# A change to a kernel

A Trainium2 kernel in raw Bass. Each change is traced through the code before it is run; then its result is given, and at the end why.

## The inputs

The reference program's inputs, by name, type and shape:

~~~text
x: float32 [64, 128, 256]
ctx_768: float32 [64, 128, 192]
L0_xattn_w_q: float32 [256, 1024]
L0_xattn_w_k: float32 [192, 1024]
L0_xattn_w_v: float32 [192, 1024]
L0_xattn_w_o: float32 [1024, 256]
L0_xattn_b_o: float32 [256]
L0_ffn_gate: float32 [256, 8]
L0_ffn_W1: float32 [8, 256, 512]
L0_ffn_b1: float32 [8, 512]
L0_ffn_W2: float32 [8, 512, 256]
L0_ffn_b2: float32 [8, 256]
~~~

## The kernel

This version passes the check below. Parts that the changes do not touch are left out, as marked.

~~~python
from contextlib import ExitStack
import numpy as np
import concourse.bass as bass
from concourse import mybir
F32, F32R, I32, BF16 = mybir.dt.float32, mybir.dt.float32r, mybir.dt.int32, mybir.dt.bfloat16
ALU = mybir.AluOpType
ACT = mybir.ActivationFunctionType
AX = mybir.AxisListType
P = 128
HEAD = 64
EPS_LN = 1e-5
GUARD = 1e-12
TOP = 2
BIG = float(1 << 17)
EARLIER, PREV, CUR, NEXT = "earlier", "prev", "cur", "next"
class Signal:
    def __init__(self, sem, events, pairs):
        self.sem, self.events, self.pairs = sem, events, pairs
    def present(self, it):
        last = {EARLIER: self.pairs + 1, PREV: self.pairs, CUR: self.pairs - 1, NEXT: self.pairs - 2}
        first = {EARLIER: 2, PREV: 1, CUR: 0, NEXT: -1}
        return [name for name, of in self.events if first[of] <= it <= last[of]]
    def before(self, it):
        return sum(len(self.present(j)) for j in range(-1, it))
    def at(self, it, name):
        if isinstance(it, int):
            here = self.present(it)
# ... lines 28 to 30 left out
def wait(engine, signal, it, name, back=0):
    value = signal.at(it, name)
    if isinstance(value, int):
        value -= back
        if value > 0:
            engine.wait_ge(signal.sem, value)
    else:
        engine.wait_ge(signal.sem, value - back)
def program(nc, x, ctx, w_q, w_k, w_v, w_o, b_o, gate, W1, b1, W2, b2, out):
    tokens, D = x.shape
    C = ctx.shape[1]
    INNER = w_q.shape[1]
    HEADS = INNER // HEAD
    E, _, H = W1.shape
    PAIRS = tokens // (2 * P)
    HALF = HEADS // 2
    CHUNKS = INNER // P
    SCALE = HEAD ** -0.5
    DC = D // P
# ... lines 50 to 58 stand in the diff
        [("q10", CUR), ("k10", CUR)],
        [("v01", CUR), ("o1", PREV), ("f0", EARLIER), ("f1", EARLIER)],
        [("q11", CUR), ("k11", CUR), ("v10", CUR)],
        [("v11", CUR), ("t0", NEXT), ("t1", NEXT)],
        [("y0", PREV), ("y1", PREV), ("q00", NEXT)],
        [("k00", NEXT), ("q01", NEXT), ("l0", PREV)],
        [("k01", NEXT)],
    ]
    A_EVENTS = [e for slot in A_SLOTS for e in slot]
    A_BANKS = 3
    assert len(A_EVENTS) % A_BANKS == 0
# ... lines 70 to 75 left out
    with ex:
        def sem(name):
            return ex.enter_context(nc.semaphore(name))
        def signal(name, events):
            return Signal(sem(name), events, PAIRS)
        psum = [ex.enter_context(nc.psum_tensor(f"bank_{n}", [P, 512], F32))
                for n in ("a0", "a1", "a2", "s0", "s1", "t0", "t1", "v")]
        bank_a, bank_s, bank_t, bank_v = psum[0:3], psum[3:5], psum[5:7], psum[7]
        def sb_in(stack):
            return lambda name, shape, dt=F32: stack.enter_context(nc.sbuf_tensor(name, shape, dt))
        keep = sb_in(ex)
        ident = keep("ident", [P, P])
        before = keep("before", [P, E, E])
        run = keep("run", [P, E])
        region0 = keep("region0", [P, E])
        RAWS = 5
        UNIT = 1024
        STEPS = 4
        SPARE = STEPS * 2 * ROW - 2 * UNIT
# ... lines 95 to 102 left out
        stage_in = [sem(f"stage_in{n}") for n in range(RAWS)]
        const = sem("constants")
        made = sem("made")
        with ExitStack() as a:
# ... lines 107 to 110 left out
            after = sb("after", [P, E, E])
# ... lines 112 to 120 left out
            wk2 = sb("wk2", [P, INNER], F32R)
            wv2 = sb("wv2", [P, INNER], F32R)
# ... lines 123 to 127 left out
            xt = [sb(f"xt_{s}", [P, DC + 2, 2 * P], F32R) for s in "hl"]
# ... lines 129 to 217 left out
            def _(sp):
                def load_x(it):
                    row = (it + 1) * (2 * P)
                    src = x[bass.ds(row, 2 * P), :].rearrange("(b p) d -> p b d", p=P)
                    sp.dma_start(xin[:, :, :], src).then_inc(x_in, 16)
                    cs = ctx[bass.ds(row, 2 * P), :].rearrange("(b p) d -> p b d", p=P)
                    sp.dma_start(cin[:, :, 0:C], cs).then_inc(c_in, 16)
                    sp.dma_start(cin[:, :, C:2 * P], cs[:, :, P:C]).then_inc(c_in, 16)
                load_x(-1)
                for n, (sources, hi, _) in enumerate(WEIGHTS):
                    rows_each = P // len(sources)
                    for k, src in enumerate(sources):
                        sp.dma_start(raw_of(n, hi)[k * rows_each:(k + 1) * rows_each], src).then_inc(w_raw[n], 16)
                sp.dma_start(bo[:, :], b_o.rearrange("(o d) -> o d", o=1).to_broadcast([P, D])).then_inc(const, 16)
                sp.dma_start(gate_sb[:, :, :], gate.rearrange("(c p) e -> p c e", p=P)).then_inc(const, 16)
                sp.wait_ge(made, 19)
                sp.dma_start(out[tokens:tokens + TILE, :].rearrange("(b p) d -> p b d", p=P),
                             pad[:, :, 0:D]).then_inc(x1_out, 16)
                def body(it):
                    if has(it, NEXT) and not (isinstance(it, int) and it < 0):
                        wait(sp, ln1_step, it - 1, "ln1")
                        wait(sp, a_full, it - 1, "q00")
                        load_x(it)
                    if has(it, PREV):
                        wait(sp, a_done, it, "o1")
                        dst = out[bass.ds((it - 1) * (2 * P), 2 * P), :].rearrange("(b p) d -> p b d", p=P)
                        sp.dma_start(dst, x1[:, :, :]).then_inc(x1_out, 16)
                    if has(it, CUR):
                        src = x[bass.ds(it * (2 * P), 2 * P), :].rearrange("(b p) d -> p b d", p=P)
                        sp.dma_start(xres[:, :, :], src).then_inc(r_in, 16)
                body(-1)
                body(0)
                for n, (src, dst, parts) in enumerate(STAGED[:RAWS]):
                    sp.wait_ge(w_lo, n + 1)
                    sp.dma_start(staged(n, parts), src).then_inc(stage_in[n], 16)
# ... lines 253 to 258 left out
                sp.wait_ge(x1_out, 16 * (PAIRS + 1))
            @block.gpsimd
            def _(pool):
# ... lines 262 to 272 left out
                pool.iota(token_id[:, :], [[P, 2]], base=0, channel_multiplier=1,
                          allow_small_or_imprecise_dtypes=True).then_inc(made, 1)
                pool.iota(pad[:, :, ROW - 1], [[P, 2]], base=tokens, channel_multiplier=1,
                          allow_small_or_imprecise_dtypes=True).then_inc(made, 1)
                pool.iota(run[:, :], [[REGION, E]], base=0, channel_multiplier=0,
                          allow_small_or_imprecise_dtypes=True).then_inc(made, 1)
                pool.iota(region0[:, :], [[REGION, E]], base=0, channel_multiplier=0,
                          allow_small_or_imprecise_dtypes=True).then_inc(made, 1)
                pool.wait_ge(made, 15)
                pool.affine_select(out=ident[:, :], in_=ident[:, :], compare_op=ALU.not_equal, fill=1.0,
                                   base=0, pattern=[[-1, P]], channel_multiplier=1).then_inc(made, 1)
                pool.affine_select(out=upper[:, :], in_=upper[:, :], compare_op=ALU.is_ge, fill=1.0,
                                   base=0, pattern=[[-1, P]], channel_multiplier=1).then_inc(made, 1)
                pool.affine_select(out=before[:, :, :], in_=before[:, :, :], compare_op=ALU.is_ge, fill=1.0,
                                   base=0, pattern=[[-1, E], [1, E]], channel_multiplier=0).then_inc(made, 1)
                pool.affine_select(out=after[:, :, :], in_=after[:, :, :], compare_op=ALU.is_ge, fill=1.0,
                                   base=0, pattern=[[1, E], [-1, E]], channel_multiplier=0).then_inc(made, 1)
                pool.wait_ge(made, 19)
                def rstd_of(it, k):
# ... lines 292 to 295 left out
                    pool.tensor_tensor(shifted[:, k, :], mean_var[:, k, :, 1], eps[:, :],
                                       ALU.add).then_inc(pool_step.sem, 1)
# ... lines 298 to 300 left out
                def norm(it, n):
                    wait(pool, s_inv, it + 1 if n == 7 else it, f"u{n}")
                    pool.tensor_tensor(prob[:, n % 4, :, :], prob[:, n % 4, :, :], wide(inv[:, n % 4, :], P),
                                       ALU.mult).then_inc(s_norm.sem, 1)
                def body(it):
                    for n in range(8):
                        if n == 2 and has(it, NEXT):
                            rstd_of(it, 0)
                            if isinstance(it, int) and it == -1:
                                zero_keys()
                                pool.wait_ge(const, 32)
                        if n == 3 and has(it, PREV):
                            rstd_of(it, 1)
                        if n == 1 and has(it, EARLIER):
                            wait(pool, dve_step, it - 1, "ln2")
                            pool.wait_ge(sent, (it - 2) * 64 + 16)
                            for k in range(2):
                                pool.tensor_tensor(rows[:, :, k, 0:D], xn2[:, :, :], wide(ones[:, :], D),
                                                   ALU.mult).then_inc(pool_step.sem, 1)
                            pool.tensor_tensor(rows[:, :, :, D + 1], wide(token_id[:, :], 2), wide(ones[:, :], 2),
                                               ALU.mult).then_inc(pool_step.sem, 1)
                            wait(pool, pool_step, it, "ids")
                            pool.tensor_tensor(token_id[:, :], token_id[:, :], step_id[:, :],
                                               ALU.add).then_inc(pool_step.sem, 1)
                        if has(it, CUR):
                            norm(it, n)
                        if n == 6 and has(it, EARLIER):
                            wait(pool, route_step, it, "slot_b")
                            wait(pool, pool_step, it, "next_id")
                            pool.tensor_tensor(spare[:, 1:2], spare[:, 0:1], spare[:, 0:1],
                                               ALU.mult).then_inc(routed.sem, 1)
                        if n in (6, 7) and has(it, EARLIER):
                            for k in range(2):
                                pool.indirect_dma_start(
                                    lists, bass.IndirectOffsetOnAxis(ap=slot[:, k, n - 6:n - 5], axis=0),
                                    rows[:, n - 6, k, :], None).then_inc(sent, 16)
                    if has(it, CUR):
                        pool.wait_ge(r_in, (it + 1) * 16)
                        pool.tensor_tensor(xres[:, :, :], xres[:, :, :],
                                           bo[:, :].rearrange("p (o d) -> p o d", o=1).to_broadcast([P, 2, D]),
                                           ALU.add).then_inc(pool_step.sem, 1)
# ... lines 342 to 351 left out
                pool.wait_ge(sent, 64 * PAIRS + 16)
            @block.scalar
            def _(act):
                def prepare(first, last):
                    for n in range(first, last):
                        sources, hi, _ = WEIGHTS[n]
                        act.wait_ge(w_raw[n], 16 * len(sources))
                        act.activation(hi, raw_of(n, hi), ACT.Copy).then_inc(w_hi, 1)
                def copy_t(it, name, n):
                    wait(act, t_full, it, name)
                    act.activation(probt[:, n % 2, :, :], bank_t[n % 2][:, :].rearrange("p (h q) -> p h q", h=4),
                                   ACT.Copy).then_inc(t_copy.sem, 1)
# ... lines 364 to 387 left out
                def hi_out(it, name, n):
                    wait(act, v_full, it, name)
                    c = 4 * (n // 4) + 2 * (n % 2)
                    act.activation(ot[0][:, (n % 4) // 2, c:c + 2, :],
                                   bank_v[:, 0:2 * P].rearrange("p (c q) -> p c q", c=2), ACT.Copy).then_inc(v_hi.sem, 1)
                def body(it):
                    for n in range(8):
                        if isinstance(it, int) and (it, n) in WHEN:
                            prepare(*WHEN[it, n])
                        late, of = LATE[n]
                        if has(it, of):
                            copy_t(it, late, (n - 2) % 8)
                        if has(it, CUR):
                            exps(it, n)
                        for name, o in A_SLOTS[n]:
                            if (name, o) in HI_EVENTS and has(it, o):
                                hi_part(it, name)
                        if has(it, of):
                            hi_out(it, late, (n - 2) % 8)
                        if n == 7 and has(it, PREV):
                            wait(act, dve_step, it, "g_dif")
                            act.activation(g_exp[:, :, :], g_dif[:, :, :], ACT.Exp).then_inc(g_exps.sem, 1)
                iterations(act, body)
            @block.vector
            def _(dve):
# ... lines 413 to 432 left out
                def second_part(it, name):
# ... lines 434 to 466 left out
                    elif k == 0:
                        base = run[:, :].rearrange("p (o e) -> p o e", o=1).to_broadcast([P, 2, E])
# ... lines 469 to 499 left out
                def gate_top(it):
                    wait(dve, g_exps, it - 1, "g_exp")
                    dve.tensor_reduce(g_sum[:, :], g_exp[:, :, :], AX.X, ALU.add).then_inc(routes, 1)
# ... lines 503 to 505 left out
                    dve.tensor_tensor(g_raw[:, :, :], g_exp[:, :, :], wide(g_inv[:, :], E), ALU.mult).then_inc(routes, 1)
# ... lines 507 to 519 left out
                    dve.tensor_tensor(flat(g_gem[:, :, :, :]), flat(g_ge[:, :, :, :]), both(before), ALU.mult).then_inc(routes, 1)
                    wait(dve, route_step, it, "g_gt")
                    dve.tensor_tensor(flat(g_gtm[:, :, :, :]), flat(g_gt[:, :, :, :]), both(after), ALU.mult).then_inc(routes, 1)
                    wait(dve, route_step, it, "g_gtm")
                    dve.tensor_tensor(flat(g_cmp[:, :, :, :]), flat(g_gem[:, :, :, :]), flat(g_gtm[:, :, :, :]),
                                      ALU.add).then_inc(routes, 1)
                    wait(dve, route_step, it, "g_cmp")
                    dve.tensor_reduce(g_rank[:, :, :], g_cmp[:, :, :, :], AX.X, ALU.add).then_inc(routes, 1)
                    wait(dve, route_step, it, "g_rank")
                    dve.tensor_scalar(g_mask[:, :, :], g_rank[:, :, :], float(TOP), None, ALU.is_lt).then_inc(routes, 1)
                def gate_weights(it):
                    wait(dve, route_step, it, "g_mask")
                    dve.tensor_tensor(g_sel[:, :, :], g_mask[:, :, :], g_raw[:, :, :], ALU.mult).then_inc(routes, 1)
                    wait(dve, route_step, it, "g_sel")
                    dve.tensor_reduce(g_ssum[:, :], g_sel[:, :, :], AX.X, ALU.add).then_inc(routes, 1)
# ... lines 535 to 539 left out
                    dve.tensor_tensor(g_w[:, :, :], g_sel[:, :, :], wide(g_sinv[:, :], E), ALU.mult).then_inc(routes, 1)
                def slots_of(it):
                    wait(dve, a_done, it, "f0")
                    dve.tensor_tensor(p_hi[:, :, :], p_pos[:, :, :], g_mask[:, :, :], ALU.mult).then_inc(routes, 1)
                    dve.scalar_tensor_tensor(p_lo[:, :, :], p_pos[:, :, :], -BIG, g_mask[:, :, :],
                                             ALU.add, ALU.mult).then_inc(routes, 1)
# ... lines 546 to 553 left out
                    dve.tensor_tensor(p_wa[:, :, :], p_ea[:, :, :], g_w[:, :, :], ALU.mult).then_inc(routes, 1)
                    dve.tensor_tensor(p_wb[:, :, :], p_eb[:, :, :], g_w[:, :, :], ALU.mult).then_inc(routes, 1)
                    wait(dve, route_step, it, "p_wb")
                    wait(dve, pool_step, it, "ids")
                    dve.tensor_reduce(rows[:, :, 0, D:D + 1], p_wa[:, :, :], AX.X, ALU.add).then_inc(routes, 1)
                    dve.tensor_reduce(rows[:, :, 1, D:D + 1], p_wb[:, :, :], AX.X, ALU.add).then_inc(routes, 1)
                    dve.tensor_scalar(slot[:, 0, :], p_a[:, :], BIG, None, ALU.add).then_inc(routes, 1)
                    dve.tensor_copy(slot[:, 1, :], p_b[:, :]).then_inc(routes, 1)
                def body(it):
# ... lines 563 to 611 left out
            def _(pe):
# ... lines 613 to 633 left out
                def values(it, name, n):
# ... lines 635 to 644 left out
                    for h in range(4):
                        head = 4 * (n % 2) + h
                        side = slice((h % 2) * HEAD, (h % 2 + 1) * HEAD)
                        last = pe.matmul(bank_v[side, (h // 2) * P:(h // 2 + 1) * P],
                                         vv[:, g, b, head * HEAD:(head + 1) * HEAD], probt[:, n % 2, h, :],
                                         start=True, stop=True, skip_group_check=True)
                    last.then_inc(v_full.sem, 1)
                def product(it, name):
                    dst = a_bank(it, name)
                    kind, k = name[0], int(name[-1])
                    wait(pe, a_done, it, name, A_BANKS)
                    if kind == "t":
                        wait(pe, ln1_step, it, "ln1")
                        pe.wait_ge(c_in, (it + 2) * 32)
                        for c in range(DC):
                            pe.transpose(dst[:, c * P:(c + 1) * P], xn[:, k, c * P:(c + 1) * P], ident[:, :])
                        for c in range(2):
                            last = pe.transpose(dst[:, (DC + c) * P:(DC + c + 1) * P],
                                                cin[:, k, c * P:(c + 1) * P], ident[:, :])
                    elif kind == "q":
                        g = int(name[1])
                        if k == 0:
                            wait(pe, a_done, it if g == 0 else it - 1, "t1" if g == 0 else "q00")
                        for j in range(2):
                            col = slice((4 * g + 2 * k + j) * P, (4 * g + 2 * k + j + 1) * P)
                            for c in range(DC):
                                last = three(dst[:, j * 2 * P:(j + 1) * 2 * P], [wq[s][:, c, col] for s in range(2)],
                                             [xt[s][:, c, :] for s in range(2)], c == 0, c == DC - 1)
                    elif kind == "k":
                        g = int(name[1])
# ... lines 675 to 681 stand in the diff
                    elif kind == "v":
# ... lines 683 to 689 stand in the diff
                    elif kind == "o":
                        wait(pe, v_lo, it, "u5" if k == 0 else "u7")
                        for c in range(CHUNKS):
                            last = three(dst[:, 0:D], [ot[s][:, k, c, :] for s in range(2)],
                                         [wo[s][:, c, :] for s in range(2)], c == 0, c == CHUNKS - 1)
                    elif kind == "y":
                        wait(pe, dve_step, it, "ln2")
                        for c in range(DC):
                            last = pe.transpose(dst[:, c * P:(c + 1) * P], xn2[:, k, c * P:(c + 1) * P], ident[:, :])
                    elif kind == "l":
                        wait(pe, a_done, it, "y1")
                        for b in range(2):
                            for c in range(DC):
                                last = pe.matmul(dst[:, b * E:(b + 1) * E], yt[:, b, c, :], gate_sb[:, c, :],
                                                 start=c == 0, stop=c == DC - 1)
                    elif k == 0:
                        wait(pe, route_step, it, "g_mask")
                        pe.matmul(dst[:, 0:2 * E], upper[:, :], g_mask[:, :, :].rearrange("p b e -> p (b e)"),
                                  start=True, stop=False, skip_group_check=True)
                        last = pe.matmul(dst[:, E:2 * E], all_ones[:, :], g_mask[:, 0, :], start=False, stop=True,
                                         skip_group_check=True)
                    else:
                        for b in range(2):
                            last = pe.matmul(dst[:, 0:E], all_ones[:, :], g_mask[:, b, :], start=b == 0, stop=b == 1)
                    last.then_inc(a_full.sem, 1)
                def body(it):
                    for n in range(8):
                        if isinstance(it, int) and it == -1 and n == 5:
                            pe.wait_ge(w_lo, Q_READY)
                        if isinstance(it, int) and it == -1 and n == 6:
                            pe.wait_ge(w_lo, K_READY)
                        if isinstance(it, int) and it == 0 and n == 0:
                            pe.wait_ge(w_lo, V_READY)
                            pe.wait_ge(zeroed, 4)
                        if isinstance(it, int) and it == 1 and n == 0:
                            pe.wait_ge(w_lo, NW)
                            pe.wait_ge(const, 32)
                        late, of = LATE[n]
                        if has(it, of):
                            transposes(it, late, (n - 2) % 8)
                        if has(it, CUR):
                            scores(it, n)
                        for name, o in A_SLOTS[n]:
                            if has(it, o):
                                product(it, name)
                        if has(it, of):
                            values(it, late, (n - 2) % 8)
                pe.wait_ge(made, 19)
                iterations(pe, body)
# ... lines 739 to 745 stand in the diff
            b1t = sb("b1t", [P, E * HC])
            b2_all = sb("b2_all", [P, E * D])
            one = lambda name, *shape, dt=F32: sb(name, [1, *shape], dt)
            count = one("count", E)
            up_i, tiles_i = one("up_i", E, dt=I32), one("tiles_i", E, dt=I32)
            tiles_f, ahead, upto, jump = one("tiles_f", E), one("ahead", E), one("upto", E), one("jump", E)
            ahead_m = one("ahead_m", E, E)
            tile_no = one("tile_no", TILES)
            past = one("past", TILES, E)
            expert_f, offset_f, row_f, row_c = (one("expert_f", TILES), one("offset_f", TILES),
                                                one("row_f", TILES), one("row_c", TILES))
# ... lines 757 to 762 stand in the diff
                names = "abc"[:len(shape)]
                return view.rearrange(f"p ({' '.join(names)}) -> p {' '.join(names)}", **dict(zip(names, shape)))
            hid = in_stage(0, HC, TILE)
            xs = in_stage(UNIT, STEPS, 2, ROW)
            ysum = in_stage(UNIT + STEPS * 2 * ROW, STEPS, 2, D)
            tag = sb("tag", [P, STEPS, 2])
            number = sb("number", [P, STEPS, 2], I32)
            turn = sb("turn", [P, 2])
            xst = [sb(f"xst_{s}", [P, 2, DC, TILE], F32R) for s in "hl"]
            hidt = [sb(f"hidt_{s}", [P, 2, HC, TILE], F32R) for s in "hl"]
            wst = [[sb(f"wst_{h}{k}", [P, SPAN], F32R)[:, :] for k in range(2)] for h in "hl"]
            bst = sb("bst", [P, 2, HC])
            bank_x, bank_h, bank_y = psum[0:2], [psum[2:4], psum[4:6]], psum[6:8]
            def part_of(n, s):
                which, e = STAGED[n][1]
                w, parts = (w1, DC) if which == 0 else (w2, HC)
                return w[s][:, e * SPAN:(e + 1) * SPAN].rearrange("p (c n) -> p c n", c=parts)
# ... lines 780 to 784 left out
            def wait_split(engine, n):
                who, count = splitter(n)
                engine.wait_ge(stage_lo[who], count)
            stage_hi, stage_lo = sem("stage_hi"), {"dve": sem("stage_lo_dve"), "pool": sem("stage_lo_pool")}
            bias_in, bias_full, bias_done = sem("bias_in"), sem("bias_full"), sem("bias_done")
            table, numbered, padded = sem("table"), sem("numbered"), sem("padded")
            x_tile = [sem(f"x_tile{n}") for n in range(STEPS)]
# ... lines 792 to 806 stand in the diff
                sp.dma_start(b1_rows[:, :], b1.rearrange("e (c p) -> (e c) p", p=P)).then_inc(bias_in, 16)
                sp.dma_start(b2_all[:, :], b2.rearrange("e d -> (e d)").rearrange("(o n) -> o n", o=1)
                             .to_broadcast([P, E * D])).then_inc(bias_in, 16)
                sp.wait_ge(table, 1)
                for e in range(E):
                    end = sp.value_load(end_of[0:1, e:e + 1], min_val=e * REGION, max_val=e * REGION + tokens)
# ... lines 813 to 824 stand in the diff
                        row = sp.value_load(row_of[0:1, bass.ds(j, 1)], min_val=0, max_val=E * REGION)
                        sp.dma_start(xs[:, u, :, :], lists[bass.ds(row, TILE), :].rearrange("(b p) d -> p b d", p=P)
                                     ).then_inc(x_tile[u], 16)
                tiles(sp, body)
            @block.gpsimd
# ... lines 830 to 862 stand in the diff
                    act.wait_ge(stage_in[n % RAWS], 16 * (n // RAWS + 1))
                    act.activation(part_of(n, 0), staged(n, parts), ACT.Copy).then_inc(stage_hi, 1)
                    m = n + RAWS - 2
                    if RAWS <= m < len(STAGED):
                        wait_split(act, n - 2)
                        act.dma_start(staged(m, STAGED[m][2]), STAGED[m][0]).then_inc(stage_in[m % RAWS], 16)
                def x_part(j, u):
                    act.wait_ge(x_full, j + 1)
                    act.activation(xst[0][:, u % 2, :, :], bank_x[u % 2][:, :].rearrange("p (c t) -> p c t", c=DC),
                                   ACT.Copy).then_inc(x_hi, 1)
                def set_weights(j, u):
                    e = act.value_load(weights_of[0:1, bass.ds(j, 1)], min_val=0, max_val=(E - 1) * SPAN)
# ... lines 875 to 880 stand in the diff
                    act.activation(hidt[0][:, u % 2, at, :], hid[:, at, :], ACT.Copy).then_inc(h_hi, 1)
# ... lines 882 to 900 stand in the diff
                    for n in range(first, last):
                        if splitter(n)[0] == "dve":
                            dve.wait_ge(stage_hi, n + 1)
                            dve.tensor_tensor(part_of(n, 1), staged(n, STAGED[n][2]), part_of(n, 0).bitcast(F32),
                                              ALU.subtract).then_inc(stage_lo["dve"], 1)
                split(0, RAWS)
                t = iter(range(2, 99))
                def next_step(instruction):
                    instruction.then_inc(table, 1)
                    dve.wait_ge(table, next(t))
                dve.tensor_copy(end_of[:, :], run[0:1, :]).then_inc(table, 1)
                next_step(dve.tensor_tensor(count[:, :], run[0:1, :], region0[0:1, :], ALU.subtract))
                next_step(dve.tensor_scalar(up_i[:, :], count[:, :], float(TILE - 1), None, ALU.add))
                next_step(dve.tensor_scalar(tiles_i[:, :], up_i[:, :], TILE.bit_length() - 1, None,
                                            ALU.arith_shift_right))
                next_step(dve.tensor_copy(tiles_f[:, :], tiles_i[:, :]))
                next_step(dve.tensor_tensor(ahead_m[:, :, :], before[0:1, :, :],
                                            tiles_f[:, :].rearrange("p (o f) -> p o f", o=1).to_broadcast([1, E, E]),
                                            ALU.mult))
# ... lines 920 to 926 stand in the diff
                next_step(dve.tensor_reduce(expert_f[:, :], past[:, :, :], AX.X, ALU.add))
                next_step(dve.tensor_scalar(expert_of[:, :], expert_f[:, :], float(E - 1), None, ALU.min))
                next_step(dve.tensor_scalar(weights_of[:, :], expert_f[:, :], float(E - 1), float(SPAN),
                                            ALU.min, ALU.mult))
                next_step(dve.tensor_tensor(past[:, :, :], past[:, :, :], per_tile(jump[:, :]), ALU.mult))
                next_step(dve.tensor_reduce(offset_f[:, :], past[:, :, :], AX.X, ALU.add))
# ... lines 933 to 939 stand in the diff
                def x_part(j, u):
                    dve.wait_ge(x_hi, j + 1)
# ... lines 942 to 948 stand in the diff
                def relu(j, u, half):
                    dve.wait_ge(h_full, 2 * j + 1 + half)
                    due(dve, h_lo, 2 * j - 1 + half)
                    for k in range(2):
                        c = 2 * half + k
                        last = dve.tensor_scalar(hid[:, c, :], bank_h[u % 2][half][:, k * TILE:(k + 1) * TILE],
                                                 bst[:, u % 2, c:c + 1], 0.0, ALU.add, ALU.max)
                    last.then_inc(h_relu, 1)
                def h_part(j, u, half):
                    dve.wait_ge(h_hi, 2 * j + 1 + half)
                    at = slice(half * HC // 2, (half + 1) * HC // 2)
                    dve.tensor_tensor(hidt[1][:, u % 2, at, :], hid[:, at, :], hidt[0][:, u % 2, at, :].bitcast(F32),
# ... lines 961 to 991 stand in the diff
                    for m, (s, r) in enumerate(((0, 1), (1, 0), (0, 0))):
                        last = pe.matmul(dst, stat[s], move[r], start=start and m == 0, stop=stop and m == 2)
                    return last
                def turn_x(j, u):
                    if isinstance(j, int):
                        pe.wait_ge(x_tile[u], 16 * (j // STEPS + 1))
                    else:
                        pe.wait_ge(x_tile[u], (j - u) * (16 // STEPS) + 16)
                    for c in range(DC):
# ... lines 1001 to 1004 left out
                def up(j, u):
                    pe.wait_ge(x_lo, j + 1)
                    pe.wait_ge(w_set, j + 1)
                    for hc in range(HC):
                        for c in range(DC):
                            last = three(bank_h[u % 2][hc // 2][:, (hc % 2) * TILE:(hc % 2 + 1) * TILE],
                                         [wst[s][u % 2][:, c * H + hc * P:c * H + (hc + 1) * P] for s in range(2)],
                                         [xst[s][:, u % 2, c, :] for s in range(2)], c == 0, c == DC - 1)
                        if hc % 2:
                            last.then_inc(h_full, 1)
                def place(j):
                    return pe.value_load(weights_of[0:1, bass.ds(j, 1)], min_val=0, max_val=(E - 1) * SPAN)
                def down(j, u, e):
                    pe.wait_ge(h_lo, 2 * (j + 1))
                    for b in range(2):
                        for c in range(HC):
                            last = three(bank_y[u % 2][:, b * D:(b + 1) * D],
# ... lines 1022 to 1042 stand in the diff
def kernel(x, ctx_768, L0_xattn_w_q, L0_xattn_w_k, L0_xattn_w_v, L0_xattn_w_o, L0_xattn_b_o, L0_ffn_gate,
           L0_ffn_W1, L0_ffn_b1, L0_ffn_W2, L0_ffn_b2):
    import concourse.bacc as bacc
    from concourse.bass_utils import run_bass_kernel_spmd
    nc = bacc.Bacc("TRN2", target_bir_lowering=False, num_devices=1)
    B, S, D = x.shape
    given = {
        "x": np.ascontiguousarray(x).reshape(B * S, D),
# ... lines 1051 to 1056 left out
    out = nc.dram_tensor("out", (B * S + 2 * P, D), F32, kind="ExternalOutput").ap()
    program(nc, *aps, out)
    r = run_bass_kernel_spmd(nc, [arrays], core_ids=[0])
    return r.results[0]["out"][:B * S].reshape(B, S, D)
~~~

## The check

Each version is built for the chip and then run in the instruction-level simulator with its race detector on. The run must end, and the outputs must be finite and agree with the reference within bounds. A version can fail by a data race, a semaphore race, a deadlock, NaN or inf, wrong values, a read of memory that it has not written, or a refusal by the build. The simulator fills memory that was never written with NaN and refuses most reads of bytes that still belong to an earlier tile. The race detector takes semaphore waits and drains, with what follows from them, as order. Queue order serves between TensorE's matmuls and transposes, except in the row-tile case below; on another engine it does not order a compute instruction's write after an earlier compute instruction's read, whatever the distance. It also counts as data races, when nothing orders them, two engines on one PSUM bank and 32-partition quadrant, reads included; two matmuls from different row tiles of one tiling mode into one bank and quadrant; and two Pool instructions in which different Q7 cores both read or both write the same 16 partitions, the cores being counted from each operand's start partition. A wait on an engine's compute instruction covers its earlier compute instructions. Most reads of SBUF or PSUM bytes last written under another tensor's name are refused, padding included.

## Change 1, to the kernel above

~~~diff
--- before.py
+++ after.py
@@ -50,9 +50,9 @@
     HC = H // P
     TILE = 2 * P
     REGION = tokens + TILE
-    TILES = TOP * tokens // TILE + E
+    TILES = (TOP * tokens + E * (TILE - 1)) // TILE
     ROW = D + 2
-    assert C == P + HEAD and D == 2 * P and HEADS == 16 and TILES % 2 == 0 and PAIRS >= 4
+    assert C == P + HEAD and D == 2 * P and HEADS == 16 and PAIRS >= 4
     lists = nc.dram_tensor("lists", ((E + 1) * REGION, ROW), F32, kind="Internal").ap()
     A_SLOTS = [
         [("v00", CUR), ("o0", PREV)],
@@ -675,7 +675,7 @@
                         for j in range(2):
                             col = slice((4 * g + 2 * k + j) * P, (4 * g + 2 * k + j + 1) * P)
                             o = dst[:, j * 2 * P:(j + 1) * 2 * P]
-                            pe.matmul(o, wk2[0:HEAD, col], xt[1][0:HEAD, DC + 1, :], start=True, stop=False)
+                            pe.matmul(o, wk2[:, col], xt[1][:, DC + 1, :], start=True, stop=False)
                             pe.matmul(o, wk2[:, col], xt[0][:, DC + 1, :], start=False, stop=False)
                             last = three(o, [wk[s][:, col] for s in range(2)],
                                          [xt[s][:, DC, :] for s in range(2)], False, True)
@@ -683,7 +683,7 @@
                         g = int(name[1])
                         col = slice(g * HALF * HEAD, (g + 1) * HALF * HEAD)
                         tok = slice(k * P, (k + 1) * P)
-                        pe.matmul(dst[:, :], xt[1][0:HEAD, DC + 1, tok], wv2[0:HEAD, col], start=True, stop=False)
+                        pe.matmul(dst[:, :], xt[1][:, DC + 1, tok], wv2[:, col], start=True, stop=False)
                         pe.matmul(dst[:, :], xt[0][:, DC + 1, tok], wv2[:, col], start=False, stop=False)
                         last = three(dst[:, :], [xt[s][:, DC, tok] for s in range(2)],
                                      [wv[s][:, col] for s in range(2)], False, True)
@@ -739,7 +739,8 @@
         with ExitStack() as stack:
             sb = sb_in(stack)
             SPAN = DC * H
-            assert TILES % STEPS == 0 and SPAN == HC * D == 1024 and RAWS == 5 and E * HC <= P
+            FULL = (TILES - 1) // STEPS * STEPS
+            assert 1 < TILES - FULL <= STEPS and SPAN == HC * D == 1024 and RAWS == 5 and E * HC <= P
             w1 = [sb(f"w1_{s}", [P, E * SPAN], F32R) for s in "hl"]
             w2 = [sb(f"w2_{s}", [P, E * SPAN], F32R) for s in "hl"]
             b1_rows = sb("b1_rows", [E * HC, P])
@@ -757,6 +758,8 @@
             expert_of = one("expert_of", TILES, dt=I32)
             weights_of = one("weights_of", TILES, dt=I32)
             row_of = one("row_of", TILES, dt=I32)
+            opens, laps, need_of = one("opens", TILES), one("laps", TILES), one("need_of", TILES, dt=I32)
+            half_no = one("half_no", 1 + (TILES + 1) // 2 * 2)
             end_of = one("end_of", E, dt=I32)
             def in_stage(first, *shape):
                 view = stage[:, first:first + int(np.prod(shape))]
@@ -792,15 +795,21 @@
             x_full, x_hi, x_lo, tagged = sem("x_full"), sem("x_hi"), sem("x_lo"), sem("tagged")
             w_set, turned = sem("w_set"), sem("turned")
             h_full, h_relu, h_hi, h_lo = sem("h_full"), sem("h_relu"), sem("h_hi"), sem("h_lo")
-            y_full, y_biased, y_weighted, added = sem("y_full"), sem("y_biased"), sem("y_weighted"), sem("added")
+            y_full, y_scaled, y_ready = sem("y_full"), sem("y_scaled"), sem("y_ready")
+            added = [sem(f"added{k}") for k in range(2)]
             def due(engine, s, value):
                 if not isinstance(value, int) or value > 0:
                     engine.wait_ge(s, value)
+            def landed_from(engine, j, u):
+                if not isinstance(j, int) or j >= STEPS:
+                    engine.wait_ge(added[u % 2], (j - u) * 16 + (u // 2 + 1 - STEPS // 2) * 32)
             def tiles(engine, body):
-                body(0, False)
-                with engine.Fori(1, TILES // STEPS - 1) as it:
-                    body(it * STEPS, False)
-                body(TILES - STEPS, True)
+                body(0, STEPS)
+                with engine.Fori(1, FULL // STEPS) as it:
+                    body(it * STEPS, STEPS)
+                body(FULL, TILES - FULL)
+            def present(j):
+                return not isinstance(j, int) or j < TILES
             block = stack.enter_context(nc.Block())
             @block.sync
             def _(sp):
@@ -813,12 +822,12 @@
                     sp.dma_start(lists[bass.ds(end, TILE), :].rearrange("(b p) d -> p b d", p=P),
                                  pad[:, :, :]).then_inc(padded, 16)
                 sp.wait_ge(padded, 16 * E)
-                sp.wait_ge(table, 18)
+                sp.wait_ge(table, 21)
                 for n in range(len(STAGED)):
                     if n + RAWS >= len(STAGED) and n % RAWS in (1, 2, 3):
                         wait_split(sp, n)
-                def body(j0, last):
-                    for u in range(STEPS):
+                def body(j0, count):
+                    for u in range(count):
                         j = j0 + u
                         due(sp, x_full, j + 1 - STEPS)
                         due(sp, tagged, j + 1 - STEPS)
@@ -830,33 +839,33 @@
             def _(pool):
                 pool.iota(tile_no[:, :], [[1, TILES]], base=0, channel_multiplier=0,
                           allow_small_or_imprecise_dtypes=True).then_inc(numbered, 1)
+                pool.iota(half_no[:, 1:], [[1, (TILES + 1) // 2], [0, 2]], base=0, channel_multiplier=0,
+                          allow_small_or_imprecise_dtypes=True).then_inc(numbered, 1)
                 pool.memset(turn[:, :], 0.0).then_inc(turned, 1)
                 for n in range(len(STAGED)):
                     if splitter(n)[0] == "pool":
                         pool.wait_ge(stage_hi, n + 1)
                         pool.tensor_tensor(part_of(n, 1), staged(n, STAGED[n][2]), part_of(n, 0).bitcast(F32),
                                            ALU.subtract).then_inc(stage_lo["pool"], 1)
-                def weigh(j, u):
-                    pool.wait_ge(y_biased, j + 1)
-                    for b in range(2):
-                        pool.tensor_tensor(ysum[:, u, b, :], ysum[:, u, b, :],
-                                           tag[:, u, b:b + 1].to_broadcast([P, D]), ALU.mult).then_inc(y_weighted, 1)
                 def add(j, u):
+                    if not isinstance(j, int) or j > 1:
+                        pool.wait_ge(added[u % 2], (j - u) * 16 + u // 2 * 32)
+                    if not isinstance(j, int) or j > 0:
+                        landed = pool.value_load(need_of[0:1, bass.ds(j, 1)], min_val=32, max_val=16 * TILES)
+                        pool.wait_ge(added[(u + 1) % 2], landed)
                     pool.wait_ge(turned, j + 1)
-                    pool.wait_ge(y_weighted, 2 * (j + 1))
-                    due(pool, added, j * 32)
+                    pool.wait_ge(y_ready, j + 1)
                     pool.tensor_tensor(turn[:, 1:2], turn[:, 0:1], turn[:, 0:1], ALU.mult).then_inc(turned, 1)
                     for b in range(2):
                         pool.indirect_dma_start(out, bass.IndirectOffsetOnAxis(ap=number[:, u, b:b + 1], axis=0),
-                                                ysum[:, u, b, :], None, compute_op=ALU.add).then_inc(added, 16)
-                def body(j0, last):
-                    for u in range(STEPS):
-                        weigh(j0 + u, u)
-                        if u > 0 or not isinstance(j0, int) or j0 > 0:
-                            add(j0 + u - 1, (u - 1) % STEPS)
+                                                ysum[:, u, b, :], None, compute_op=ALU.add).then_inc(added[u % 2], 16)
+                def body(j0, count):
+                    for u in range(count):
+                        add(j0 + u, u)
+                pool.wait_ge(table, 21)
                 tiles(pool, body)
-                add(TILES - 1, STEPS - 1)
-                pool.wait_ge(added, 32 * TILES)
+                for k in range(2):
+                    pool.wait_ge(added[k], (TILES + 1 - k) // 2 * 32)
             @block.scalar
             def _(act):
                 for n, (_, _, parts) in enumerate(STAGED):
@@ -875,6 +884,14 @@
                     for s in range(2):
                         act.activation(wst[s][u % 2], w1[s][:, bass.ds(e, SPAN)].bitcast(F32), ACT.Copy)
                     act.activation(bst[:, u % 2, :], b1t[:, bass.ds(e // (SPAN // HC), HC)], ACT.Copy).then_inc(w_set, 1)
+                def weigh(j, u):
+                    act.wait_ge(tagged, j + 1)
+                    act.wait_ge(y_full, j + 1)
+                    landed_from(act, j, u)
+                    for b in range(2):
+                        last = act.activation(ysum[:, u, b, :], bank_y[u % 2][:, b * D:(b + 1) * D], ACT.Copy,
+                                              scale=tag[:, u, b:b + 1])
+                    last.then_inc(y_scaled, 1)
                 def h_part(j, u, half):
                     act.wait_ge(h_relu, 2 * j + 1 + half)
                     at = slice(half * HC // 2, (half + 1) * HC // 2)
@@ -882,19 +899,22 @@
                 for n in range(len(STAGED) - RAWS, len(STAGED)):
                     wait_split(act, n)
                 act.wait_ge(bias_done, 1)
-                act.wait_ge(table, 18)
-                def body(j0, last):
+                act.wait_ge(table, 21)
+                def body(j0, count):
                     if isinstance(j0, int) and j0 == 0:
                         for u in range(2):
                             x_part(u, u)
                             set_weights(u, u)
-                    for u in range(STEPS):
+                    for u in range(count):
                         h_part(j0 + u, u, 0)
                         h_part(j0 + u, u, 1)
-                        if not last or u < STEPS - 2:
+                        if u > 0 or not isinstance(j0, int) or j0 > 0:
+                            weigh(j0 + u - 1, (u - 1) % STEPS)
+                        if present(j0 + u + 2):
                             x_part(j0 + u + 2, u)
                             set_weights(j0 + u + 2, u)
                 tiles(act, body)
+                weigh(TILES - 1, (TILES - 1) % STEPS)
             @block.vector
             def _(dve):
                 def split(first, last):
@@ -920,7 +940,7 @@
                 next_step(dve.tensor_reduce(ahead[:, :], ahead_m[:, :, :], AX.X, ALU.add))
                 next_step(dve.tensor_tensor(upto[:, :], ahead[:, :], tiles_f[:, :], ALU.add))
                 next_step(dve.tensor_scalar(jump[:, :], tiles_f[:, :], -float(TILE), float(REGION), ALU.mult, ALU.add))
-                dve.wait_ge(numbered, 1)
+                dve.wait_ge(numbered, 2)
                 per_tile = lambda v: v.rearrange("p (o e) -> p o e", o=1).to_broadcast([1, TILES, E])
                 next_step(dve.tensor_tensor(past[:, :, :], tile_no[:, :].rearrange("p (j o) -> p j o", o=1)
                                             .to_broadcast([1, TILES, E]), per_tile(upto[:, :]), ALU.is_ge))
@@ -933,7 +953,10 @@
                 next_step(dve.scalar_tensor_tensor(row_f[:, :], tile_no[:, :], float(TILE), offset_f[:, :],
                                                    ALU.mult, ALU.add))
                 next_step(dve.tensor_scalar(row_c[:, :], row_f[:, :], float(E * REGION), None, ALU.min))
-                dve.tensor_copy(row_of[:, :], row_c[:, :]).then_inc(table, 1)
+                next_step(dve.tensor_copy(row_of[:, :], row_c[:, :]))
+                next_step(dve.tensor_tensor(opens[:, 1:TILES], expert_f[:, 1:TILES], expert_f[:, 0:TILES - 1], ALU.is_gt))
+                next_step(dve.tensor_tensor(laps[:, 1:TILES], opens[:, 1:TILES], half_no[:, 1:TILES], ALU.add))
+                dve.tensor_scalar(need_of[:, 1:TILES], laps[:, 1:TILES], 1.0, 32.0, ALU.max, ALU.mult).then_inc(table, 1)
                 split(RAWS, len(STAGED))
                 dve.wait_ge(bias_full, 1)
                 dve.tensor_copy(b1t[:, :], bank_y[0][:, 0:E * HC]).then_inc(bias_done, 1)
@@ -942,7 +965,7 @@
                     dve.tensor_tensor(xst[1][:, u % 2, :, :], bank_x[u % 2][:, :].rearrange("p (c t) -> p c t", c=DC),
                                       xst[0][:, u % 2, :, :].bitcast(F32), ALU.subtract).then_inc(x_lo, 1)
                 def tags(j, u):
-                    due(dve, added, (j + 1 - STEPS) * 32)
+                    landed_from(dve, j, u)
                     dve.wait_ge(x_full, j + 1)
                     dve.tensor_copy(tag[:, u, :], xs[:, u, :, D])
                     dve.tensor_copy(number[:, u, :], xs[:, u, :, D + 1]).then_inc(tagged, 1)
@@ -961,31 +984,30 @@
                                       ALU.subtract).then_inc(h_lo, 1)
                 def bias2(j, u):
                     e = dve.value_load(expert_of[0:1, bass.ds(j, 1)], min_val=0, max_val=E - 1)
-                    dve.wait_ge(y_full, j + 1)
-                    due(dve, added, (j + 1 - STEPS) * 32)
+                    dve.wait_ge(y_scaled, j + 1)
                     for b in range(2):
-                        last = dve.tensor_tensor(ysum[:, u, b, :], bank_y[u % 2][:, b * D:(b + 1) * D],
-                                                 b2_all[:, bass.ds(e * D, D)], ALU.add)
-                    last.then_inc(y_biased, 1)
+                        last = dve.scalar_tensor_tensor(ysum[:, u, b, :], b2_all[:, bass.ds(e * D, D)],
+                                                        tag[:, u, b:b + 1], ysum[:, u, b, :], ALU.mult, ALU.add)
+                    last.then_inc(y_ready, 1)
                 dve.wait_ge(bias_in, 32)
                 for n in range(len(STAGED) - 3, len(STAGED)):
                     wait_split(dve, n)
-                def body(j0, last):
+                def body(j0, count):
                     if isinstance(j0, int) and j0 == 0:
                         x_part(0, 0)
                         x_part(1, 1)
-                    for u in range(STEPS):
+                    for u in range(count):
                         relu(j0 + u, u, 0)
                         relu(j0 + u, u, 1)
                         h_part(j0 + u, u, 0)
                         h_part(j0 + u, u, 1)
-                        if not last or u < STEPS - 2:
+                        if present(j0 + u + 2):
                             x_part(j0 + u + 2, u)
                         tags(j0 + u, u)
                         if u > 0 or not isinstance(j0, int) or j0 > 0:
                             bias2(j0 + u - 1, (u - 1) % STEPS)
                 tiles(dve, body)
-                bias2(TILES - 1, STEPS - 1)
+                bias2(TILES - 1, (TILES - 1) % STEPS)
             @block.tensor
             def _(pe):
                 def three(dst, stat, move, start, stop):
@@ -1022,21 +1044,21 @@
                                          [hidt[s][:, u % 2, c, b * P:(b + 1) * P] for s in range(2)],
                                          [w2[s][:, bass.ds(e + c * D, D)] for s in range(2)], c == 0, c == HC - 1)
                     last.then_inc(y_full, 1)
-                def body(j0, last):
+                def body(j0, count):
                     if isinstance(j0, int) and j0 == 0:
                         turn_x(0, 0)
                         turn_x(1, 1)
                         up(0, 0)
-                    for u in range(STEPS):
+                    for u in range(count):
                         e = place(j0 + u)
-                        if not last or u < STEPS - 2:
+                        if present(j0 + u + 2):
                             turn_x(j0 + u + 2, (u + 2) % STEPS)
-                        if not last or u < STEPS - 1:
+                        if present(j0 + u + 1):
                             up(j0 + u + 1, (u + 1) % STEPS)
                         down(j0 + u, u, e)
                 pe.wait_ge(bias_in, 32)
                 pe.transpose(bank_y[0][:, 0:E * HC], b1_rows[:, :], ident[0:E * HC, 0:E * HC]).then_inc(bias_full, 1)
-                pe.wait_ge(table, 18)
+                pe.wait_ge(table, 21)
                 for n in range(len(STAGED) - 3, len(STAGED)):
                     wait_split(pe, n)
                 tiles(pe, body)
~~~

### Trace

1. The diff, hunk by hunk.
- TILES gets a new formula and the evenness assert goes.
- k product: the first matmul reads `wk2[:, col]` and `xt[1][:, DC + 1, :]` on 128 partitions instead of 0:HEAD.
- v product: the same widening for `xt[1]` and `wv2`.
- `FULL` is new, with a new assert.
- New one-partition tensors: `opens`, `laps`, `need_of`, `half_no`.
- New semaphores `y_scaled`, `y_ready`, `added[0..1]`; new `landed_from`, `present`; `tiles` gets a short tail.
- sp waits `table` 21 and loops over `count`.
- Pool: iota into `half_no`; `weigh` removed; `add` waits on both `added`, one value loaded from `need_of`.
- ScalarE: new `weigh` reads `bank_y` and `tag`, writes `ysum`.
- VectorE: `numbered` 2, three more table steps, `landed_from` in `tags`, `bias2` in place on `ysum`.
- TensorE: `present`, `table` 21.

2. TILES. With tokens a multiple of 256, the new value is 2·tokens/256 + (255·E)//256, the old value minus 1. The old value was a multiple of 4, so TILES is 3 mod 4, FULL = TILES − 3, the tail has 3 tiles and the assert holds. The sum of ceil(count/256) over experts is at most (2·tokens + 255·E)/256, so no tile is lost. Inside the loop j + 2 is at most FULL − 2, so `present` returning True for a register is right.

3. The k and v matmuls. `cin[:, :, C:2 * P]` is loaded from `cs[:, :, P:C]`, so chunk DC + 1 of xt holds the last 64 context columns twice. `xt[0][:, DC + 1]` against all of `wk2` is one line below. Does the widened matmul add a term? If `wk2` stacks the hi part on 0:64 and the lo part on 64:128, the added term is lo times lo, far below the other products. The lines that fill `wk2`, `wv2` and `xt[1]` are left out, so whether `xt[1][64:128, DC + 1]` is written cannot be read. Both matmuls become full-row TensorE instructions, ordered by the queue.

4. `table`. The old count: `end_of` 1, five steps to `ahead_m` 6, three to `jump` 9, `past` 10, five to `offset_f` 15, `row_f` 16, `row_c` 17, `row_of` 18, agreeing with the old 18. Now `opens` 19, `laps` 20, `need_of` 21. `numbered` reaches 2 after both iotas, and VectorE waits for 2 before `laps`.

5. `need_of`. The iota writes `half_no[1..]` = 0,0,1,1,…, TILES + 1 elements, matching the size 1 + (TILES + 1). So `half_no[j]` = (j − 1)//2 and need = 32·max(1, (j − 1)//2 + opens[j]). Index 0 is never written, and `add` skips the load for the int j = 0; the loop begins at j = 4. Tile j − 1 landed means `added[(j−1)%2]` ≥ ((j − 1)//2 + 1)·32, which is the value when the tile opens an expert. Otherwise it waits for tile j − 3: j = 4 gives 32 on `added[1]`, tile 1. At j = 1 and 2 the max makes it wait for tile 0 and tile 1. The largest value, j = TILES − 1, is 16·(TILES − 1), within `max_val`.

6. Pool's first wait, `(j - u) * 16 + u // 2 * 32`, equals (j//2)·32: j = 2 gives 32, j = 4 gives 64, j = 7 gives 96. That is tile j − 2 landed. Only tiles j − 1 and j of one expert overlap. Do they name the same rows of `out`? A token stands once in an expert's list, and pad rows sit only in the expert's last tile, at positions below 256 of the pad, so no row repeats. Tiles past the last expert all read row E·REGION with `opens` 0 after the first; what that region holds is written in lines left out, so this overlap stays open.

7. Waits on `added`. Each tile sends two DMAs of 16, and all waits are multiples of 32 taken while later tiles of that parity must be held back. `landed_from(j)` gives j = 4: 64 − 32 = 32 on `added[0]`, tile 0; j = 6: 64, tile 2; both tile j − 4. Is the next increment, from tile j − 2, ordered after these waits? On ScalarE, `weigh(j)` comes after `weigh(j − 2)`, whose `y_scaled` leads through `bias2` and `y_ready` to `add(j − 2)`. On VectorE, `tags(j)` follows `bias2(j − 2)`. So tile 2's DMAs may be raising `added[0]` from 32 toward 64 when `tags(4)` waits for 32. Pool issued them only after its own wait for 32 passed, so the value 32 is first reached by tile 0 alone. The wait cannot be met by other increments.

8. `weigh`. It waits `tagged` j + 1 for `tag`, `y_full` j + 1 for `bank_y`, and tile j − 4 landed for `ysum[:, u]`. The overwrite of `tag[:, u]` by `tags(j + 4)` waits for tile j landed, which follows `y_ready` and `y_scaled`. The result y·tag + b2·tag equals the old (y + b2)·tag. `bias2` waits `y_scaled`, which also carries `tagged`. A PSUM input with an SBUF pointer scale is legal on ScalarE, and both tensor inputs of `bias2` start at partition 0.

9. `bank_y` reuse. The reader of `bank_y[u % 2]` moved from VectorE to ScalarE. What holds `down(j + 2)` back until `weigh(j)` has read? `down(j + 2)` waits `h_lo` 2(j + 3), from VectorE's `h_part(j + 2)`, which waits `h_hi` 2j + 5 and 2j + 6 from ScalarE's `h_part(j + 2)`. ScalarE's order is h_part(j + 1), weigh(j), x_part, set_weights, h_part(j + 2). A wait on a later ScalarE instruction covers `weigh(j)`, so the bank is guarded.

10. Deadlock. `weigh(0)` needs `tags(0)`, which needs VectorE's `x_part(2)` and ScalarE's `x_part(2)`, both in step 0, before it. `bias2(0)` in VectorE's step 1 follows `x_part(3)`, which needs ScalarE's `x_part(3)` after `weigh(0)`; `weigh(0)` needs `down(0)`, which TensorE issues after `up(1)`, needing only `x_lo` 2 and `w_set` 2. `tags(4)` needs tile 0 landed, released by `bias2(0)`. No cycle forms. The last tile has u = 2, matching `(TILES - 1) % STEPS`. Final waits: even tiles (TILES + 1)//2, odd tiles TILES//2, both correct.

11. Pool neighbours. The two iotas write partition 0 only and the `turn` memset follows, the same core per partition. The `turn` product still waits `turned` j + 1. With `weigh` gone, `number` reaches Pool through `tagged`, `y_scaled`, `y_ready`.

12. Weighing. No certain fault was found. The riskiest new access is the pair of overlapping accumulate DMAs into `out` from tiles j − 1 and j; `pool.wait_ge(added[(u + 1) % 2], landed)` closes it at expert boundaries and disjoint tokens close it within an expert. The open point is the surplus tiles of step 6, which would give a data race if several occur with equal row numbers. The forecast is a pass.

Verdict before the run: it passes the check (chance of passing: 57 in 100).

### Result

The version failed with a data race.

~~~text
RaceCondition: Single-core race (core 0)
READ(out) without proper synchronization with prior op WRITE(out) that updates added0 to 1104, but this READ only waited on added0 >= 1088. Both are SDMA packets (numbered per (queue, engine) ring, over the whole run, in the order their producers registered them): prior is packet #265 on SWDGE queue 0 (qPoolDynamic) engine 0; current is packet #267 on SWDGE queue 0 (qPoolDynamic) engine 0: same ring (engine 0), but no packet from #265 up to (not including) #267 carries DMB, and a bit on the later packet itself orders nothing before it. Remedy: DMB on the earlier packet (or one between them) if [cut]
Prior Instruction I-3916 :  PL DMACopy out=[dt.float32@out_set:[[256, 8448], [1, 256]]] in=[dt.float32@stage_set+3088:[[5136, 128], [1, 256]], dt.int32@number_set:[[8, 128], [1, 1]], R[Pool_last_index_3914]] queue=qPoolDynamic mode=Copy oob_is_err=True cce_op=AluOpType.add single_packet=False ant_dge_precooked=False  update:S[added0]+=16
Current Instruction I-3936 :  PL DMACopy out=[dt.float32@out_set:[[256, 8448], [1, 256]]] in=[dt.float32@stage_set+3600:[[5136, 128], [1, 256]], dt.int32@number_set+2:[[8, 128], [1, 1]], R[Pool_last_index_3934]] queue=qPoolDynamic mode=Copy oob_is_err=True cce_op=AluOpType.add single_packet=False ant_dge_precooked=False  update:S[added1]+=16
~~~

## Trying a fix

Step 6 left this fault open. The update to 1104 on `added0` is tile 68's first DMA; the wait for 1088 is tile 69's `need_of` with `opens` 0. `expert_f` needs a clamp at E - 1 for the preceding tile only. The message's remedy is cut.

~~~diff
--- before.py
+++ after.py
@@ -955,5 +955,6 @@
                 next_step(dve.tensor_scalar(row_c[:, :], row_f[:, :], float(E * REGION), None, ALU.min))
                 next_step(dve.tensor_copy(row_of[:, :], row_c[:, :]))
-                next_step(dve.tensor_tensor(opens[:, 1:TILES], expert_f[:, 1:TILES], expert_f[:, 0:TILES - 1], ALU.is_gt))
+                next_step(dve.scalar_tensor_tensor(opens[:, 1:TILES], expert_f[:, 0:TILES - 1], float(E - 1),
+                                                   expert_f[:, 1:TILES], ALU.min, ALU.is_lt))
                 next_step(dve.tensor_tensor(laps[:, 1:TILES], opens[:, 1:TILES], half_no[:, 1:TILES], ALU.add))
                 dve.tensor_scalar(need_of[:, 1:TILES], laps[:, 1:TILES], 1.0, 32.0, ALU.max, ALU.mult).then_inc(table, 1)
~~~

A surplus tile after another now compares E - 1 with E, so `opens` is 1; real tiles keep their values. Tile 69 waits for 1120 on `added[0]`, and tile 70 for 1120 on `added[1]`, below `max_val` 1136. The `table` count, tensors and space stay the same. Both waits name DMAs already issued, so no cycle forms. The remaining risk is a wrong value or late race that the stop at tile 69 hid, which looks small. Chance of passing: 88 in 100.

The patched version passed the check.

The run confirms that the stated race is gone and that no further fault shows in the check; nothing was run on a chip. The patch cures the fault and gives up only the overlap between neighbouring surplus tiles. The forecast's "`max_val` 1136" presumes TILES = 71, hence E = 8, which no single printed line states. The bound does not hang on it, since the largest need is 16·(TILES − 1), below 16·TILES.

## Why change 1 failed

The rule is in the Trainium skill, "DMA: Bandwidth & Descriptors": an accumulating DMA on bytes that an earlier DMA accumulates into has to wait for the earlier one's semaphore, even on one ring. Before the change, `due(pool, added, j * 32)` in `add` serialised all tiles.

On a chip. The skill page's rule is broken too, but the returned result is unharmed if the surplus tiles name only pad rows; the lines that fill `lists` at `E * REGION` are left out, so this is not shown (not run).

The trace in hindsight. Step 6 reached the place and left it: "what that region holds is written in lines left out, so this overlap stays open." The content did not matter. Two tiles that read the same rows of `lists` copy the same `xs[:, u, :, D + 1]` into `number`, so their destination rows coincide whatever is stored there.

Step 12 named the race "if several occur with equal row numbers", then forecast a pass without counting the surplus tiles. Step 2 had shown TILES to be a worst-case bound, so counts that need less padding leave surplus tiles. Neighbours among them race; tiles further apart are ordered by the wait for tile j − 2.

Step 2 also miscounts: "j + 2 is at most FULL − 2". The loop's last j is FULL − 1, so j + 2 reaches FULL + 1, still below TILES = FULL + 3. Its conclusion stands.

Step 7 asks too much with "must be held back". A later increment is also safe when it is ordered after the increments that the wait counted, which is what the step's end shows. The widened matmuls of step 3 remain in the patched version.

To carry over. When a full serialisation of accumulating DMAs is relaxed on the ground that neighbouring tiles name disjoint rows, compute the wait value for the filler tiles past the real work as well. Tiles clamped to one source row share their destination indices, whatever that row holds.
